# A change to a kernel

A Trainium2 kernel in raw Bass. Each change is traced through the code before it is run; then its result is given, and at the end why.

## The inputs

From the reference program:

~~~python
kernel_name = 'mk_macaron_d2_jaxref_r8_976b86'
~~~

The reference program's inputs, by name, type and shape:

~~~text
L0_attn_x: float32 [2, 1024, 128]
L0_attn_Wi: float32 [256, 128]
L0_attn_bi: float32 [128]
L0_attn_Wf: float32 [256, 128]
L0_attn_bf: float32 [128]
L0_attn_Wg: float32 [256, 128]
L0_attn_bg: float32 [128]
L0_attn_Wo: float32 [256, 128]
L0_attn_bo: float32 [128]
L0_attn_Weg: float32 [128, 128]
L0_attn_beg: float32 [128]
L0_attn_gamma: float32 [128]
L0_attn_beta: float32 [128]
L0_ffn_Wqkv: float32 [6, 128, 3072]
L0_ffn_q_scale: float32 [6, 64]
L0_ffn_k_scale: float32 [6, 64]
L0_ffn_Wo: float32 [6, 1024, 128]
L0_ffn_ln_g: float32 [6, 128]
L0_ffn_ln_b: float32 [6, 128]
L0_ffn_W1: float32 [6, 128, 682]
L0_ffn_b1: float32 [6, 682]
L0_ffn_W2: float32 [6, 341, 128]
L0_ffn_b2: float32 [6, 128]
L1_attn_weight_qkv: float32 [128, 384]
L1_attn_out_w: float32 [128, 128]
L1_attn_out_b: float32 [128]
L1_ffn_wg1: float32 [128, 32]
L1_ffn_bg1: float32 [32]
L1_ffn_wg2: float32 [32, 40]
L1_ffn_bg2: float32 [40]
L1_ffn_We: float32 [20, 128, 128]
L1_ffn_be: float32 [20, 128]
~~~

## The kernel

This version passes the check below. Parts that the changes do not touch are left out, as marked.

~~~python
from contextlib import ExitStack
import numpy as np
import concourse.bass as bass
from concourse import mybir
F32 = mybir.dt.float32
F16 = mybir.dt.float16
BF16 = mybir.dt.bfloat16
I32 = mybir.dt.int32
ALU = mybir.AluOpType
ACT = mybir.ActivationFunctionType
AX = mybir.AxisListType
P = 128
B, T = 2, 1024
NT = T // P
DEPTH, HEADS, DH, WIN = 6, 16, 64, 32
# ... lines 16 to 19 left out
INNER = HEADS * DH
FF = int(P * 4 * 2 / 3)
FFC = [(0, 128), (128, 128), (256, FF - 256)]
PAD = WIN + 1
# ... lines 24 to 27 left out
NEWTON = 12
NEG = -1e30
LV = 9
CH = 16
ROUND = 8 * CH
EXPERTS, TOPK, GH = 20, 2, 32
def rope_tables():
# ... lines 35 to 41 left out
    scale = (base[None, :] ** power[:, None]).astype(np.float32)
    scale = np.concatenate([scale, scale], -1)
# ... lines 44 to 54 left out
def rsqrt_steps(dve, done, at, v, y, t, least, add, between={}):
    k = 0
    def step(instruction):
        nonlocal k
        k += 1
        instruction.then_inc(done, 1)
        if k in between:
            between[k]()
        dve.wait_ge(done, at + k)
    step(dve.tensor_scalar(v, v, add, least, ALU.add, ALU.max))
    step(dve.tensor_scalar(y.bitcast(I32), v.bitcast(I32), 1, None, ALU.logical_shift_right))
    step(dve.tensor_scalar(y.bitcast(I32), y.bitcast(I32), -1.0, RSQRT_SEED, ALU.mult, ALU.add))
    for _ in range(3):
        step(dve.tensor_tensor(t, y, y, ALU.mult))
        step(dve.scalar_tensor_tensor(out=t, in0=t, scalar=-0.5, in1=v, op0=ALU.mult, op1=ALU.mult))
        step(dve.scalar_tensor_tensor(out=y, in0=t, scalar=1.5, in1=y, op0=ALU.add, op1=ALU.mult))
    assert k == NEWTON
# ... lines 72 to 84 left out
    def sb(name, shape, dt=F32):
        return ctx.enter_context(nc.sbuf_tensor(name, shape, dt))
# ... lines 87 to 89 left out
    def sem(name):
        if not held:
            ctx.callback(give_back)
        held.append(nc.alloc_semaphore(name=name))
        return held[-1]
# ... lines 95 to 98 left out
def load_phase(nc, c, d):
    with ExitStack() as ctx:
        sb, ps, sem = scope(nc, ctx)
        xt = sb("xt", [P, B * NT, P])
        rows = sb("rows", [P, P])
# ... lines 104 to 106 left out
        x_in, cleared, rows_in, mask_in, rest_in = sem("x_in"), sem("cleared"), sem("rows_in"), sem("mask_in"), sem("rest_in")
        ident_done, x_turned, rows_turned, copied, swapped = (
            sem("ident_done"), sem("x_turned"), sem("rows_turned"), sem("copied"), sem("swapped"))
        single = ["L0_attn_bi", "L0_attn_bf", "L0_attn_bo", "L0_attn_bg", "L0_attn_beg", "L0_attn_gamma", "L0_attn_beta", "L1_attn_out_b"]
        c.col = {name: DEPTH * LV + i for i, name in enumerate(single)}
        with nc.Block() as block:
            @block.gpsimd
            def _(pool):
                pool.memset(c.ident[:, :], 0.0).then_inc(ident_done, 1)
                pool.memset(rows[:, :], 0.0).then_inc(cleared, 1)
# ... lines 117 to 121 left out
                pool.tensor_copy(c.identb[:, :], c.ident[:, :]).then_inc(copied, 1)
                pool.memset(c.xA[:, :, 0:PAD], 0.0).then_inc(cleared, 1)
                pool.memset(c.xB[:, :, 0:PAD], 0.0).then_inc(cleared, 1)
                pool.memset(c.xA[:, :, PAD + T:], 0.0).then_inc(cleared, 1)
                pool.memset(c.ones[:, :], 1.0).then_inc(cleared, 1)
# ... lines 127 to 135 left out
            def _(act):
                act.wait_ge(cleared, 1)
                with nc.allow_non_contiguous_dma(reason="short vectors"):
# ... lines 139 to 141 left out
                    for name, row, s, w in layered:
                        act.dma_start(rows[row:DEPTH * LV:LV, 0:w], d[name][:, s:s + w]).then_inc(rows_in, 16)
# ... lines 144 to 151 left out
                for g in range(4):
                    b, t = g // 2, (g % 2) * 4
                    act.copy(c.X[:, b, PAD + t * P:PAD + (t + 4) * P], turned[g][:, :, :].rearrange("f t p -> f (t p)")).then_inc(copied, 1)
                act.wait_ge(rows_turned, 1)
                act.copy(c.cols[:, :], turned_rows[:, :]).then_inc(copied, 1)
            @block.vector
            def _(dve):
                dve.wait_ge(rest_in, 16 * 3)
                for i in range(2):
                    halves = [c.qks[:, j, :].rearrange("p (l a d) -> p l a d", a=2, d=DH // 2) for j in (i, 2 + i)]
                    for a in range(2):
                        dve.tensor_copy(halves[1][:, :, a, :], halves[0][:, :, 1 - a, :]).then_inc(swapped, 1)
            @block.tensor
            def _(pe):
# ... lines 166 to 172 left out
                pe.transpose(turned_rows[:, :], rows[:, :], c.ident[:, :]).then_inc(rows_turned, 1)
def norm_phase(nc, c, name, src, dst, affine=None):
    NGR = B * NG
    with ExitStack() as ctx:
        sb, ps, sem = scope(nc, ctx)
# ... lines 178 to 184 left out
        back = [ps(f"{name}back{g}", [P, 4 * P]) for g in range(NGR)]
        tok_ready, stat, aggr, var_ready, newton = sem(name + "tok_ready"), sem(name + "stat"), sem(name + "aggr"), sem(name + "var_ready"), sem(name + "newton")
        xn_ready, back_ready, out_done = sem(name + "xn_ready"), sem(name + "back_ready"), sem(name + "out_done")
        place = [(g // NG, PAD + (g % NG) * GT) for g in range(NGR)]
        with nc.Block() as block:
            @block.tensor
            def _(pe):
                for g, (b, s) in enumerate(place):
                    for j in range(4):
                        last = pe.transpose(tok[g][:, j, :], src[:, b, s + j * P:s + (j + 1) * P], c.ident[:, :])
                    last.then_inc(tok_ready, 1)
                for g in range(NGR):
                    pe.wait_ge(xn_ready, 4 * (g + 1))
                    for j in range(4):
                        last = pe.transpose(back[g][:, j * P:(j + 1) * P], xn[:, g, j, :], c.ident[:, :])
                    last.then_inc(back_ready, 1)
            @block.vector
            def _(dve):
                for g in range(NGR):
                    dve.wait_ge(tok_ready, g + 1)
                    for j in range(4):
                        dve.bn_stats(stats[:, g, j, :], tok[g][:, j, :]).then_inc(stat, 1)
# ... lines 207 to 213 left out
                rsqrt_steps(dve, newton, 0, var[:, :], rstd[:, :], tmp[:, :], 0.0, 1e-5)
# ... lines 215 to 219 left out
            def _(act):
                for g, (b, s) in enumerate(place):
                    act.wait_ge(back_ready, g + 1)
                    if affine:
                        gain, offset = (c.cols[:, c.col[x]:c.col[x] + 1] for x in affine)
                        act.activation(dst[:, b, s:s + GT], back[g][:, :], ACT.Identity, bias=offset, scale=gain).then_inc(out_done, 1)
                    else:
                        act.copy(dst[:, b, s:s + GT], back[g][:, :]).then_inc(out_done, 1)
def residual_phase(nc, c, name, scale):
    with ExitStack() as ctx:
        _, _, sem = scope(nc, ctx)
        done = sem(name)
        with nc.Block() as block:
            @block.vector
            def _(dve):
                for b in range(B):
                    dve.scalar_tensor_tensor(out=c.X[:, b, PAD:PAD + T], in0=c.xA[:, b, PAD:PAD + T], scalar=scale, in1=c.X[:, b, PAD:PAD + T],
                                             op0=ALU.mult, op1=ALU.add).then_inc(done, 1)
QUADS = HEADS // 4
TILES = B * NT
GROUP = 2
GCOLS = GROUP * P
GROUPS = TILES // GROUP
class TransformerSemaphores:
    def __init__(self, sem, nm):
# ... lines 245 to 248 left out
        self.table, self.cleared = sem(nm + "_table"), sem(nm + "_cleared")
# ... lines 250 to 252 left out
        self.q_ssq, self.k_ssq, self.newton = sem(nm + "_q_ssq"), sem(nm + "_k_ssq"), sem(nm + "_newton")
        self.q_sum, self.k_sum, self.q_scaled, self.k_scaled = (
            sem(nm + "_q_sum"), sem(nm + "_k_sum"), sem(nm + "_q_scaled"), sem(nm + "_k_scaled"))
        self.q_turned, self.k_turned, self.qt_ready, self.kt_ready, self.k_moved = (
# ... lines 257 to 259 left out
        self.summed = sem(nm + "_summed")
        self.inverted, self.p_scaled, self.p_turned, self.pt_ready = (
            sem(nm + "_inverted"), sem(nm + "_p_scaled"), sem(nm + "_p_turned"), sem(nm + "_pt_ready"))
        self.v_done, self.v_ready, self.pv_done = sem(nm + "_v_done"), sem(nm + "_v_ready"), sem(nm + "_pv_done")
# ... lines 264 to 271 stand in the diff
def tile_place(n):
    layer, rest = divmod(n, TILES)
    b, t = divmod(rest, NT)
    return layer, b, t
def group_place(g):
    layer, b, t = tile_place(GROUP * g)
    return layer, b, t * P
def tensor_program(pe, c, s, N):
    bank = c.bank
    qk = [bank[:, h * 512:(h + 1) * 512] for h in range(2)]
# ... lines 282 to 288 stand in the diff
        pe.wait_ge(s.xq_ready, 2 * n + 2)
        if n:
            pe.wait_ge(s.k_prod, 2 * n)
        for h in range(2):
            last = pe.matmul(qk[h], c.xq[n % 4][:, :], c.Wqk[layer % 2][:, h * 512:(h + 1) * 512], start=True, stop=True)
        last.then_inc(s.q_done, 1)
    def project_k(n):
        layer = tile_place(n)[0]
        pe.wait_ge(s.q_prod, 2 * n + 2)
        for h in range(2):
            last = pe.matmul(qk[h], c.xq[n % 4][:, :], c.Wqk[layer % 2][:, INNER + h * 512:INNER + (h + 1) * 512], start=True, stop=True)
        last.then_inc(s.k_done, 1)
    def turn_q(n):
        pe.wait_ge(s.q_scaled, n + 1)
        if n:
# ... lines 304 to 317 stand in the diff
        pe.wait_ge(s.kt_ready, 4 * n + 4)
        pe.wait_ge(s.k_moved, 2 * n + 2)
        for h in range(2):
            pe.matmul(sc[:, h * 512:(h + 1) * 512], c.identb[:, :], c.mask[:, t, :].unsqueeze(1).to_broadcast([P, 8, KEYS]),
                      start=True, stop=False, skip_group_check=True)
        for pair in range(PAIRS):
            for w in range(NW):
                last = pe.matmul(sc[WIN * w:WIN * w + WIN, pair * 2 * KEYS:(pair + 1) * 2 * KEYS],
# ... lines 326 to 329 left out
    def values(n, w):
        layer = tile_place(n)[0]
        pe.wait_ge(s.wvo_ready, 4 * (layer + 1))
        if w == 0 and n:
            pe.wait_ge(s.v_ready, 4 * n)
            before, j = divmod(n + 1, TILES)
            if before + 1 < N // TILES and 6 <= j < 8:
# ... lines 337 to 346 stand in the diff
        last.then_inc(s.v_done, 1)
# ... lines 348 to 354 stand in the diff
            last = pe.transpose(vp[:, quad * P:(quad + 1) * P], c.probs[n % 2][:, quad, pc, :, :].rearrange("p h j -> p (h j)"),
                                c.ident[:, :])
        last.then_inc(s.p_turned, 1)
    def attend(n):
        pe.wait_ge(s.v_ready, 4 * n + 4)
        pe.wait_ge(s.pt_ready, 2 * n + 2)
        if n:
            pe.wait_ge(s.x_done, n)
        first = NW * (n % 2)
        for pc in range(2):
            for quad in range(QUADS):
                for w in range(NW):
                    slot = (first + w - 1 + pc) % (2 * NW)
                    last = pe.matmul(o[WIN * w:WIN * w + WIN, 0:P], c.PT[:, pc, quad * P + WIN * w:quad * P + WIN * w + WIN],
                                     c.Vw[:, slot, quad * P:(quad + 1) * P],
                                     start=(pc == 0 and quad == 0), stop=(pc == 1 and quad == QUADS - 1), skip_group_check=True)
        last.then_inc(s.pv_done, 1)
    def turn_output(n):
        pe.wait_ge(s.o_ready, n + 1)
        pe.transpose(o[:, P:2 * P], c.at[:, :], c.ident[:, :]).then_inc(s.o_turned, 1)
    def turn_weights(layer, half):
# ... lines 376 to 380 left out
        for k in range(HALF):
            pair = half * HALF + k
            last = pe.transpose(vp[:, k * P:(k + 1) * P], c.Wv[:, pair * P:(pair + 1) * P], c.ident[:, :])
        last.then_inc(s.wv_turned, 1)
    def join_weights(layer, hq):
# ... lines 386 to 389 left out
        rows = slice(64 * par, 64 * par + 64)
        for quad in range(QUADS):
            pair = 2 * quad + hq // 2
            last = pe.matmul(vp[:, quad * P:(quad + 1) * P], c.WvT[rows, pair, :], c.Wo[rows, pair, :], start=True, stop=True)
        last.then_inc(s.wvo_done, 1)
# ... lines 395 to 476 stand in the diff
                turn_weights(layer + 1, j - 6)
            else:
                join_weights(layer + 1, j - 8)
def vector_program(dve, c, s, N):
# ... lines 481 to 487 stand in the diff
        return a.rearrange("p (h a d) -> p h a d", a=2, d=DH // 2)[:, :, ::-1, :]
    def rotate(i, n, prod):
# ... lines 490 to 525 stand in the diff
        dve.tensor_reduce(c.mx[:, :], sc.rearrange("p (h j) -> p h j", j=KEYS), AX.X, ALU.max).then_inc(s.max_done, 1)
        dve.wait_ge(s.max_done, n + 1)
        if n >= 2:
            dve.wait_ge(s.p_turned, 2 * (n - 1))
        for pc in range(2):
            dve.tensor_tensor(c.probs[n % 2][:, :, pc, :, :],
                              sc.rearrange("p (q h a j) -> p q h a j", h=4, a=2, j=WIN)[:, :, :, pc, :],
                              c.mx[:, :].rearrange("p (q h) -> p q h", h=4).unsqueeze(3).to_broadcast([P, QUADS, 4, WIN]),
                              ALU.subtract).then_inc(s.centred, 1)
    def row_sums(n):
        dve.wait_ge(s.exp_done, n + 1)
        if n >= 2:
            dve.wait_ge(s.inverted, n - 1)
        dve.tensor_reduce(c.rsum[n % 2][:, :].rearrange("p (q h) -> p q h", h=4),
                          c.probs[n % 2][:, :, :, :, :].rearrange("p q a h j -> p q h a j"), AX.XY, ALU.add).then_inc(s.summed, 1)
    def invert(n):
        dve.wait_ge(s.summed, n + 1)
        if n >= 2:
            dve.wait_ge(s.p_scaled, 2 * (n - 1))
        dve.reciprocal(c.rinv[n % 2][:, :], c.rsum[n % 2][:, :]).then_inc(s.inverted, 1)
    def residual(n):
        layer, b, t = tile_place(n)
        at = PAD + t * P
        dve.wait_ge(s.o_turned, n + 1)
# ... lines 550 to 570 stand in the diff
        dve.wait_ge(s.f_lin, g + 1)
# ... lines 572 to 578 stand in the diff
    def finish(g):
        layer, b, at = group_place(g)
        k = layer * LV + 2
# ... lines 582 to 614 stand in the diff
    fa, fb = bank[:, 3072:3584], bank[:, 3584:4096]
    def square_q(n):
        act.wait_ge(s.q_done, n + 1)
        if n:
            act.wait_ge(s.q_ssq, n)
        act.activation(c.sq[:, 0:INNER], qk, ACT.Square).then_inc(s.q_sq, 1)
    def square_k(n):
        act.wait_ge(s.k_done, n + 1)
        if n:
            act.wait_ge(s.k_ssq, n)
        act.activation(c.sq[:, INNER:], qk, ACT.Square).then_inc(s.k_sq, 1)
    def take_q(n):
        if n:
            act.wait_ge(s.scored, n)
        for half in range(2):
            act.wait_ge(s.q_turned, 2 * n + half + 1)
            act.copy(c.QT[:, half * HALF:(half + 1) * HALF, :],
                     sc[:, half * 512:(half + 1) * 512].rearrange("p (k m) -> p k m", m=P)).then_inc(s.qt_ready, 1)
    def take_k(n):
        act.wait_ge(s.k_moved, 2 * n + 2)
        for half in range(2):
            act.wait_ge(s.k_turned, 2 * n + half + 1)
            for par in range(2):
                rows = slice(64 * par, 64 * par + 64)
                act.copy(c.KT[n % 2][rows, half * HALF:(half + 1) * HALF, par, WIN:],
                         sc[rows, half * 512:(half + 1) * 512].rearrange("p (k m) -> p k m", m=P)).then_inc(s.kt_ready, 1)
    def exponent(n):
        act.wait_ge(s.centred, 2 * n + 2)
        pr = c.probs[n % 2][:, :, :, :, :].rearrange("p q a h j -> p (q a h j)")
        act.activation(pr, pr, ACT.Exp).then_inc(s.exp_done, 1)
    def take_values(n, w):
        act.wait_ge(s.v_done, 4 * n + w + 1)
        if n:
            act.wait_ge(s.pv_done, n)
        act.copy(c.Vw[:, NW * (n % 2) + w, :], vp).then_inc(s.v_ready, 1)
    def take_probs(n, pc):
        act.wait_ge(s.p_turned, 2 * n + pc + 1)
        if n:
            act.wait_ge(s.pv_done, n)
        act.copy(c.PT[:, pc, :], vp).then_inc(s.pt_ready, 1)
    def take_output(n):
        act.wait_ge(s.pv_done, n + 1)
        if n:
            act.wait_ge(s.o_turned, n)
        act.copy(c.at[:, :], o[:, 0:P]).then_inc(s.o_ready, 1)
# ... lines 660 to 669 left out
    def scale(g):
        layer = group_place(g)[0]
        act.wait_ge(s.f_flipped, g + 1)
# ... lines 673 to 730 stand in the diff
        if layer >= 2:
            pool.wait_ge(s.k_prod, 2 * TILES * (layer - 1))
        scale = c.qks[:, 2 * (i % 2) + i // 2, layer * DH:(layer + 1) * DH]
        pool.tensor_tensor(c.rl[layer % 2][:, i, :].rearrange("p (t d) -> p t d", d=DH), c.rope[:, i, :, :],
                           scale.unsqueeze(1).to_broadcast([P, NT, DH]), ALU.mult).then_inc(s.table, 1)
    def shift(n):
        layer, b, t = tile_place(n)
        at = PAD + t * P
        if layer:
            pool.wait_ge(s.f_x, GROUPS * (layer - 1) + (n % TILES) // GROUP + 1)
        if n >= 4:
            pool.wait_ge(s.v_done, 4 * (n - 3))
        pool.tensor_copy(c.xq[n % 4][0:64, :], c.xA[0:64, b, at:at + P]).then_inc(s.xq_ready, 1)
        pool.wait_ge(s.xq_ready, 2 * n + 1)
        pool.tensor_copy(c.xq[n % 4][64:P, :], c.xA[64:P, b, at - 1:at - 1 + P]).then_inc(s.xq_ready, 1)
        pool.wait_ge(s.xq_ready, 2 * n + 2)
    def move_k(n):
        if n:
            pool.wait_ge(s.kt_ready, 4 * n)
        if n >= 2:
            pool.wait_ge(s.scored, n - 1)
        for par in range(2):
            rows = slice(64 * par, 64 * par + 64)
            if n % NT == 0:
                pool.memset(c.KT[n % 2][rows, :, par, 0:WIN], 0.0).then_inc(s.k_moved, 1)
            else:
                pool.tensor_copy(c.KT[n % 2][rows, :, par, 0:WIN], c.KT[1 - n % 2][rows, :, par, P:]).then_inc(s.k_moved, 1)
# ... lines 758 to 775 stand in the diff
        for pc in range(2):
            pr = c.probs[n % 2][:, :, pc, :, :]
            pool.tensor_tensor(pr, pr, c.rinv[n % 2][:, :].rearrange("p (q h) -> p q h", h=4).unsqueeze(3).to_broadcast([P, QUADS, 4, WIN]),
                               ALU.mult).then_inc(s.p_scaled, 1)
    def shift_rows(g):
        layer, b, at = group_place(g)
        pool.wait_ge(s.x_done, GROUP * (g + 1))
        if g:
            pool.wait_ge(s.f_rows, g)
        at += PAD
        pool.tensor_copy(c.fx[0:64, :], c.xB[0:64, b, at:at + GCOLS]).then_inc(s.fx_ready, 1)
        pool.wait_ge(s.fx_ready, 2 * g + 1)
        pool.tensor_copy(c.fx[64:P, :], c.xB[64:P, b, at - 1:at - 1 + GCOLS]).then_inc(s.fx_ready, 1)
        pool.wait_ge(s.fx_ready, 2 * g + 2)
# ... lines 790 to 818 stand in the diff
    for layer in range(N // TILES):
        if layer >= 2:
            sp.wait_ge(s.k_done, TILES * (layer - 1))
        sp.dma_start(c.Wqk[layer % 2][:, :], c.d["L0_ffn_Wqkv"][layer, :, 0:2 * INNER]).then_inc(s.weights_in[layer % 2], 16)
        if layer:
            sp.wait_ge(s.wvo_done, 4 * layer)
        sp.dma_start(c.Wv[:, :], c.d["L0_ffn_Wqkv"][layer, :, 2 * INNER:]).then_inc(s.stage_in, 16)
# ... lines 826 to 828 left out
        w1, w2 = c.W1[layer % 2], c.W2[layer % 2]
# ... lines 830 to 837 left out
def transformer(nc, c, nm):
    norm_phase(nc, c, nm + "n", c.X, c.xA)
    with ExitStack() as ctx:
        sb, ps, sem = scope(nc, ctx)
        c.rl = [sb(f"rl{i}" + nm, [P, 4, NT * DH]) for i in range(2)]
        c.Wqk = [sb(f"Wqk{i}" + nm, [P, 2 * INNER]) for i in range(2)]
        c.Wvo = [sb(f"Wvo{i}" + nm, [P, 4, QUADS * P]) for i in range(2)]
        c.Wv, c.Wo, c.WvT = sb("Wv" + nm, [P, INNER]), sb("Wo" + nm, [P, PAIRS, P]), sb("WvT" + nm, [P, PAIRS, P])
# ... lines 846 to 853 stand in the diff
        c.KT = [sb(f"KT{i}" + nm, [P, PAIRS, 2, WIN + P]) for i in range(2)]
        c.Vw = sb("Vw" + nm, [P, 2 * NW, QUADS * P])
        c.probs = [sb(f"probs{i}" + nm, [P, QUADS, 2, 4, WIN]) for i in range(2)]
        c.PT = sb("PT" + nm, [P, 2, QUADS * P])
        c.at = sb("at" + nm, [P, P])
        c.fx, c.fxnT = sb("fx" + nm, [P, GCOLS]), sb("fxnT" + nm, [P, GCOLS])
# ... lines 860 to 866 stand in the diff
        with nc.Block() as block:
            @block.sync
            def _(sp):
# ... lines 870 to 887 left out
def recurrence_phase(nc, c):
    with ExitStack() as ctx:
        sb, ps, sem = scope(nc, ctx)
# ... lines 891 to 893 left out
        bias = sb("gate_bias", [1, 5, P])
# ... lines 895 to 905 left out
        w_in, zeroed, w_split, table_loaded = sem("r_w_in"), sem("r_zeroed"), sem("r_w_split"), sem("r_table_loaded")
# ... lines 907 to 911 left out
        with nc.Block() as block:
            @block.sync
            def _(sp):
                for i, g in enumerate(GATES):
                    sp.dma_start(Wg[:, i, :, :], c.d[f"L0_attn_W{g}"].rearrange("(a p) n -> p a n", p=P)).then_inc(w_in, 16)
                    sp.dma_start(bias[:, i, :], c.d[f"L0_attn_b{g}"].rearrange("(a n) -> a n", a=1)).then_inc(w_in, 16)
                sp.dma_start(bias[:, 4, :], c.d["L0_attn_beg"].rearrange("(a n) -> a n", a=1)).then_inc(w_in, 16)
# ... lines 919 to 936 left out
        def tensor_steps(pe, it, first_round):
            def project(j, at, which):
                gate, part = which // 2, which % 2
# ... lines 940 to 986 left out
        with nc.Block() as block:
# ... lines 988 to 991 left out
            def _(act):
                act.activation(c.scrap[:, :], c.ones[:, 0:1], ACT.Exp).then_inc(table_loaded, 1)
        with nc.Fori(0, T // ROUND) as it:
            with nc.Block() as block:
# ... lines 996 to 999 left out
                def _(act):
                    for n in range(ROUND):
# ... lines 1002 to 1006 left out
                        act.activation(es[:, :, :].rearrange("p g b -> p (g b)"), s_bank[j][:, s * 2 * B:(s + 1) * 2 * B],
                                       ACT.Exp, scale=-1.0).then_inc(es_ready, 1)
                        act.wait_ge(o_done, n + 1)
                        act.activation(eo[:, :], o_bank[j][:, s * B:(s + 1) * B], ACT.Exp, scale=-1.0).then_inc(eo_ready, 1)
# ... lines 1011 to 1013 left out
                        act.activation(ex[:, :], e_bank[j][:, s * B:(s + 1) * B], ACT.Exp).then_inc(ex_ready, 1)
                @block.vector
                def _(dve):
                    for n in range(ROUND):
# ... lines 1018 to 1022 left out
                        dve.tensor_scalar(sg[:, :, :], es[:, :, :], 1.0, None, ALU.add).then_inc(sg_done, 1)
# ... lines 1024 to 1060 left out
                def _(pool):
                    for k in range(ROUND // CH):
                        pool.wait_ge(h_ready, (k + 1) * CH)
                        at = it * ROUND + (PAD + k * CH)
# ... lines 1065 to 1069 left out
def experts_phase(nc, c, nm):
    E, N16 = EXPERTS, B * NT
    EP = E + 8 - TOPK
    with ExitStack() as ctx:
        sb, ps, sem = scope(nc, ctx)
# ... lines 1075 to 1077 left out
        lg, pb, gates = sb("lg" + nm, [P, N16, E]), sb("pb" + nm, [P, N16, EP]), sb("gates" + nm, [P, N16, EP])
# ... lines 1079 to 1084 left out
        with ExitStack() as low:
# ... lines 1086 to 1088 left out
            w_in, small_in, h_done, gelu, logits = (sem(nm + x) for x in ("w_in", "small_in", "h_done", "gelu", "logits"))
# ... lines 1090 to 1163 left out
        with ExitStack() as low:
# ... lines 1165 to 1170 left out
            with nc.Block() as block:
# ... lines 1172 to 1205 left out
                def _(dve):
                    def add(b, t, n):
                        dve.wait_ge(turned, n + 1)
                        at = PAD + t * P
                        dve.scalar_tensor_tensor(out=c.X[:, b, bass.ds(at, P)], in0=o_ps[:, 0:P], scalar=0.5,
                                                 in1=c.X[:, b, bass.ds(at, P)], op0=ALU.mult, op1=ALU.add).then_inc(added, 1)
                    def body(b, t, n, before):
                        dve.tensor_copy(gates_now[b][:, :], gates[:, bass.ds(b * NT + t, 1), 0:E].rearrange("p n e -> p (n e)")).then_inc(gates_taken, 1)
                        dve.wait_ge(gates_taken, n + 1)
                        for e in range(E):
# ... lines 1216 to 1219 left out
                            gate, z, acc = gates_now[b][:, e:e + 1], z_ps[:, e * P:(e + 1) * P], y[b][e % 2][:, :]
# ... lines 1221 to 1226 left out
def full_attention_phase(nc, c):
    BAND = P // 4
    with ExitStack() as ctx:
        sb, ps, sem = scope(nc, ctx)
# ... lines 1231 to 1240 left out
        part = lambda i, n=1: bank[:, i * 512:(i + n) * 512]
        w_in, rounded, made, evacuated, turned_w = sem("fa_w_in"), sem("fa_rounded"), sem("fa_made"), sem("fa_evacuated"), sem("fa_turned_w")
        with nc.Block() as block:
# ... lines 1244 to 1248 left out
            def _(dve):
# ... lines 1250 to 1254 left out
                for lo in (0, P - BAND):
                    rows = slice(lo, lo + BAND)
# ... lines 1257 to 1259 left out
            def _(pe):
# ... lines 1261 to 1265 left out
                for n in range(B * NT):
                    if n % 4 == 0:
                        pe.wait_ge(evacuated, n // 4 + 1)
                    at = PAD + (n % NT) * P
# ... lines 1270 to 1276 left out
            def _(act):
                for what in range(2):
                    for g in range(4):
                        act.wait_ge(made, 4 * what + g + 1)
                        act.activation((qT, kT)[what][:, g // 2, (g % 2) * GT:(g % 2 + 1) * GT], part(4 * what + g), ACT.Copy,
                                       scale=(float(P) ** -0.5, 1.0)[what]).then_inc(evacuated, 1)
# ... lines 1283 to 1288 left out
        inverted, normed, p_turned, pt_ready = sem("fa_inverted"), sem("fa_normed"), sem("fa_p_turned"), sem("fa_pt_ready")
# ... lines 1290 to 1292 left out
        with nc.Block() as block:
# ... lines 1294 to 1308 left out
            def _(pe):
# ... lines 1310 to 1323 left out
                def attend(b, t, n):
                    pe.wait_ge(pt_ready, n + 1 + 1)
                    pe.wait_ge(y_ready, n + 1)
                    for k in range(NT):
                        last = pe.matmul(y_ps[:, 0:P], V[:, b * NT + k, :], pT[b][:, k * P:(k + 1) * P], start=(k == 0), stop=(k == NT - 1))
                    last.then_inc(y_done, 1)
# ... lines 1330 to 1344 left out
            def _(dve):
# ... lines 1346 to 1350 left out
                def rest(t, more):
# ... lines 1352 to 1357 left out
                    for b in range(B):
# ... lines 1359 to 1362 left out
                        at = t * P + PAD
                        bias = c.cols[:, c.col["L1_attn_out_b"]:c.col["L1_attn_out_b"] + 1]
# ... lines 1365 to 1368 left out
            def _(act):
                act.activation(c.scrap[:, :], c.ones[:, 0:1], ACT.Exp).then_inc(turned_w, 1)
                def exponent(b, t, n):
                    act.wait_ge(negated, n + 1)
                    if not is_zero(t):
                        act.wait_ge(p_turned, n)
                    act.activation(pr[b][:, :], s_ps[b], ACT.Exp, bias=mx[b][:, 0:1], accum_out=sm[b][:, 0:1]).then_inc(exped, 1)
# ... lines 1376 to 1388 left out
        sb, ps, sem = scope(nc, ctx)
# ... lines 1390 to 1417 left out
        sb, ps, sem = scope(nc, ctx)
# ... lines 1419 to 1423 left out
        c.X, c.xA, c.xB = (sb(x, [P, B, PAD + T + CH]) for x in ("X", "xA", "xB"))
        c.ident, c.identb = sb("ident", [P, P]), sb("identb", [P, P], BF16)
        c.ones, c.scrap = sb("ones", [P, P]), sb("scrap", [P, 1])
        c.cols = sb("cols", [P, P])
# ... lines 1428 to 1468 left out
~~~

## The check

Each version is built for the chip and then run in the instruction-level simulator with its race detector on. The run must end, and the outputs must be finite and agree with the reference within bounds. A version can fail by a data race, a semaphore race, a deadlock, NaN or inf, wrong values, a read of memory that it has not written, or a refusal by the build. The simulator fills memory that was never written with NaN and refuses most reads of bytes that still belong to an earlier tile.

## Change 1, to the kernel above

~~~diff
--- before.py
+++ after.py
@@ -264,8 +264,8 @@
         self.o_ready, self.o_turned, self.x_done = sem(nm + "_o_ready"), sem(nm + "_o_turned"), sem(nm + "_x_done")
         self.fx_ready, self.f_rows, self.f_stat, self.f_aggr = (
             sem(nm + "_fx_ready"), sem(nm + "_f_rows"), sem(nm + "_f_stat"), sem(nm + "_f_aggr"))
-        self.f_var, self.f_newton, self.f_xn, self.f_flipped = (
-            sem(nm + "_f_var"), sem(nm + "_f_newton"), sem(nm + "_f_xn"), sem(nm + "_f_flipped"))
+        self.f_var, self.table_loaded, self.f_xn, self.f_flipped = (
+            sem(nm + "_f_var"), sem(nm + "_table_loaded"), sem(nm + "_f_xn"), sem(nm + "_f_flipped"))
         self.f_xnT, self.f_gate, self.f_gelu, self.f_lin = (
             sem(nm + "_f_xnT"), sem(nm + "_f_gate"), sem(nm + "_f_gelu"), sem(nm + "_f_lin"))
         self.f_prod, self.f_out, self.f_x = sem(nm + "_f_prod"), sem(nm + "_f_out"), sem(nm + "_f_x")
@@ -282,7 +282,6 @@
     vp, o = bank[:, 1024:1536], bank[:, 1536:2048]
     sc = bank[:, 2048:3072]
     fa, fb = bank[:, 3072:3584], bank[:, 3584:4096]
-    t1 = c.t1
     def project_q(n):
         layer = tile_place(n)[0]
         pe.wait_ge(s.weights_in[layer % 2], 16 * (layer // 2 + 1))
@@ -304,14 +303,14 @@
             pe.wait_ge(s.centred, 2 * n)
         for half in range(2):
             for k in range(half * HALF, (half + 1) * HALF):
-                last = pe.transpose(sc[:, k * P:(k + 1) * P], t1[:, k * P:(k + 1) * P], c.ident[:, :])
+                last = pe.transpose(sc[:, k * P:(k + 1) * P], c.t1[n % 2][:, k * P:(k + 1) * P], c.ident[:, :])
             last.then_inc(s.q_turned, 1)
     def turn_k(n):
         pe.wait_ge(s.k_scaled, n + 1)
         for half in range(2):
             pe.wait_ge(s.qt_ready, 2 * n + half + 1)
             for k in range(half * HALF, (half + 1) * HALF):
-                last = pe.transpose(sc[:, k * P:(k + 1) * P], t1[:, INNER + k * P:INNER + (k + 1) * P], c.ident[:, :])
+                last = pe.transpose(sc[:, k * P:(k + 1) * P], c.t1[n % 2][:, INNER + k * P:INNER + (k + 1) * P], c.ident[:, :])
             last.then_inc(s.k_turned, 1)
     def score(n):
         layer, b, t = tile_place(n)
@@ -337,10 +336,10 @@
                 pe.wait_ge(s.wv_ready, 2 * (before + 1) + j - 5)
             if before + 1 < N // TILES and 8 <= j < 12:
                 pe.wait_ge(s.wvo_ready, 4 * (before + 1) + j - 7)
-        if w == 1 or w == 3:
+        if w == 1:
+            pe.wait_ge(s.pt_ready, 2 * n + 2)
+        if w >= 2:
             pe.wait_ge(s.v_ready, 4 * n + w)
-        if w == 2:
-            pe.wait_ge(s.pt_ready, 2 * n + 2)
         for hq in range(4):
             last = pe.matmul(vp[WIN * hq:WIN * hq + WIN, :], c.xq[n % 4][:, WIN * w:WIN * w + WIN], c.Wvo[layer % 2][:, hq, :],
                              start=True, stop=True)
@@ -348,7 +347,7 @@
     def turn_probs(n, pc):
         pe.wait_ge(s.p_scaled, 2 * n + pc + 1)
         if pc == 0:
-            pe.wait_ge(s.v_ready, 4 * n + 2)
+            pe.wait_ge(s.v_ready, 4 * n + 1)
         else:
             pe.wait_ge(s.pt_ready, 2 * n + 1)
         for quad in range(QUADS):
@@ -395,82 +394,82 @@
     def rows(g):
         pe.wait_ge(s.fx_ready, 2 * g + 2)
         if g:
-            pe.wait_ge(s.f_x, g)
+            pe.wait_ge(s.f_prod, 3 * g)
         for j in range(GROUP):
-            last = pe.transpose(fa[:, j * P:(j + 1) * P], c.fx[:, j * P:(j + 1) * P], c.ident[:, :])
+            last = pe.transpose(fb[:, j * P:(j + 1) * P], c.fx[:, j * P:(j + 1) * P], c.ident[:, :])
         last.then_inc(s.f_rows, 1)
     def back(g):
         pe.wait_ge(s.f_xn, GROUP * (g + 1))
+        if g:
+            pe.wait_ge(s.f_x, g)
         for j in range(GROUP):
-            last = pe.transpose(fa[:, GCOLS + j * P:GCOLS + (j + 1) * P], c.fxn[:, j, :], c.ident[:, :])
+            last = pe.transpose(fa[:, j * P:(j + 1) * P], c.fxn[:, j, :], c.ident[:, :])
         last.then_inc(s.f_flipped, 1)
     def gates(g):
         layer = group_place(g)[0]
         pe.wait_ge(s.expand_in[layer % 2], 48 * (layer // 2 + 1))
         pe.wait_ge(s.f_xnT, g + 1)
-        if g:
-            pe.wait_ge(s.f_prod, 3 * g)
         for i, (at, w) in enumerate(FFC):
-            out = (fb[0:w, 0:GCOLS], fb[0:w, GCOLS:], fa[0:w, 0:GCOLS])[i]
+            out = (fb[0:w, 0:GCOLS], fb[0:w, GCOLS:], fa[0:w, GCOLS:])[i]
             last = pe.matmul(out, c.W1[layer % 2][:, FF + at:FF + at + w], c.fxnT[:, :], start=True, stop=True)
         last.then_inc(s.f_gate, 1)
     def lins(g):
         layer = group_place(g)[0]
         pe.wait_ge(s.f_gelu, 3 * g + 3)
         for i, (at, w) in enumerate(FFC):
-            out = (fb[0:w, 0:GCOLS], fb[0:w, GCOLS:], fa[0:w, GCOLS:])[i]
+            out = (fb[0:w, 0:GCOLS], fb[0:w, GCOLS:], fa[0:w, 0:GCOLS])[i]
             last = pe.matmul(out, c.W1[layer % 2][:, at:at + w], c.fxnT[:, :], start=True, stop=True)
         last.then_inc(s.f_lin, 1)
     def contract(g):
         layer = group_place(g)[0]
         pe.wait_ge(s.f_prod, 3 * g + 3)
         for i, (at, w) in enumerate(FFC):
-            last = pe.matmul(fa[:, 0:GCOLS], c.W2[layer % 2][0:w, i, :], c.fh[0:w, i, :], start=(i == 0), stop=(i == 2))
+            last = pe.matmul(fa[:, GCOLS:], c.W2[layer % 2][0:w, i, :], c.fh[0:w, i, :], start=(i == 0), stop=(i == 2))
         last.then_inc(s.f_out, 1)
     for half in range(2):
         turn_weights(0, half)
     for hq in range(4):
         join_weights(0, hq)
     G = N // GROUP
-    for i in range(N + 6):
+    for i in range(N + 7):
         new, now, old, last = i, i - 1, i - 2, i - 3
         even, g = i % 2 == 0, (i - 4) // 2
         layer, j = divmod(i, TILES)
         if new < N:
             project_q(new)
+        if 0 <= old < N:
+            values(old, 0)
+        if 0 <= last < N:
+            turn_output(last)
+        if not even and 0 <= g < G:
+            gates(g)
+        if 0 <= old < N:
+            turn_probs(old, 0)
+        if new < N:
+            project_k(new)
         if 0 <= now < N:
             turn_q(now)
-        if 0 <= last < N:
-            attend(last)
         if 0 <= old < N:
-            values(old, 0)
+            turn_probs(old, 1)
+        if even and 0 <= g < G:
+            rows(g)
+        if 0 <= old < N:
+            values(old, 1)
         if 0 <= now < N:
             turn_k(now)
-        if 0 <= last < N:
-            turn_output(last)
+        if even and 0 <= g - 1 < G:
+            contract(g - 1)
         if 0 <= old < N:
-            values(old, 1)
-        if even and 0 <= g - 1 < G:
-            lins(g - 1)
-        if not even and 0 <= g < G:
-            back(g)
-        if new < N:
-            project_k(new)
-        if 0 <= old < N:
-            turn_probs(old, 0)
+            values(old, 2)
+            values(old, 3)
         if 0 <= now < N:
             score(now)
         if 0 <= old < N:
-            turn_probs(old, 1)
-            values(old, 2)
-        if even and 0 <= g - 1 < G:
-            contract(g - 1)
+            attend(old)
         if not even and 0 <= g < G:
-            gates(g)
-        if 0 <= old < N:
-            values(old, 3)
+            lins(g)
         if even and 0 <= g < G:
-            rows(g)
+            back(g)
         if layer + 1 < N // TILES and 6 <= j < 12:
             pe.wait_ge(s.v_ready, 4 * (old + 1))
             if j < 8:
@@ -481,7 +480,7 @@
     bank = c.bank
     qk, o, sc = bank[:, 0:1024], bank[:, 1536:2048], bank[:, 2048:3072]
     fa, fb = bank[:, 3072:3584], bank[:, 3584:4096]
-    t1, t2, sq = c.t1, c.t2, c.sq
+    t2, sq = c.t2, c.sq
     def heads(a):
         return a.rearrange("p (h d) -> p h d", d=DH)
     def swapped(a):
@@ -490,36 +489,40 @@
         layer, b, t = tile_place(n)
         part = slice(i * INNER, (i + 1) * INNER)
         table = c.rl[layer % 2]
-        dve.tensor_tensor(heads(t1[:, part]), heads(qk), table[:, 2 * i, t * DH:(t + 1) * DH].unsqueeze(1).to_broadcast([P, HEADS, DH]),
+        dve.tensor_tensor(heads(c.t1[n % 2][:, part]), heads(qk), table[:, 2 * i, t * DH:(t + 1) * DH].unsqueeze(1).to_broadcast([P, HEADS, DH]),
                           ALU.mult).then_inc(prod, 1)
-        dve.tensor_tensor(t2[:, part].rearrange("p (h a d) -> p h a d", a=2, d=DH // 2), swapped(qk),
+        dve.tensor_tensor(t2[:, :].rearrange("p (h a d) -> p h a d", a=2, d=DH // 2), swapped(qk),
                           table[:, 2 * i + 1, t * DH:(t + 1) * DH].rearrange("p (a d) -> p a d", a=2).unsqueeze(1)
                           .to_broadcast([P, HEADS, 2, DH // 2]), ALU.mult).then_inc(prod, 1)
     def rotate_q(n):
         dve.wait_ge(s.table, 4 * (tile_place(n)[0] + 1))
         dve.wait_ge(s.q_sq, n + 1)
         if n:
-            dve.wait_ge(s.q_turned, 2 * n)
-            dve.wait_ge(s.q_sum, n)
+            dve.wait_ge(s.k_sum, n)
+        if n >= 2:
+            dve.wait_ge(s.q_turned, 2 * (n - 1))
         rotate(0, n, s.q_prod)
     def rotate_k(n):
         dve.wait_ge(s.k_sq, n + 1)
-        if n:
-            dve.wait_ge(s.k_turned, 2 * n)
-            dve.wait_ge(s.k_sum, n)
+        dve.wait_ge(s.q_sum, n + 1)
+        if n >= 2:
+            dve.wait_ge(s.k_turned, 2 * (n - 1))
         rotate(1, n, s.k_prod)
     def squares_q(n):
         if n:
             dve.wait_ge(s.newton, NEWTON * n)
         dve.tensor_reduce(c.ssq[:, 0:HEADS], heads(sq[:, 0:INNER]), AX.X, ALU.add).then_inc(s.q_ssq, 1)
     def squares_k(n):
-        dve.tensor_reduce(c.ssq[:, HEADS:], heads(sq[:, INNER:]), AX.X, ALU.add).then_inc(s.k_ssq, 1)
-    def norms(n):
-        dve.wait_ge(s.q_ssq, n + 1)
-        dve.wait_ge(s.k_ssq, n + 1)
+        dve.tensor_reduce(c.ssq[:, HEADS:2 * HEADS], heads(sq[:, INNER:]), AX.X, ALU.add).then_inc(s.k_ssq, 1)
+    def norms(n, g):
+        if n < N:
+            dve.wait_ge(s.q_ssq, n + 1)
+            dve.wait_ge(s.k_ssq, n + 1)
+        if g is not None:
+            dve.wait_ge(s.f_var, g + 1)
         if n:
-            dve.wait_ge(s.q_scaled, n)
-            dve.wait_ge(s.k_scaled, n)
+            dve.wait_ge(s.q_scaled, min(n, N))
+            dve.wait_ge(s.k_scaled, min(n, N))
         rsqrt_steps(dve, s.newton, n * NEWTON, c.ssq[:, :], c.rnorm[:, :], c.ntmp[:, :], 1e-24, 0.0)
     def largest(n):
         dve.wait_ge(s.scored, n + 1)
@@ -550,21 +553,19 @@
         if layer:
             dve.wait_ge(s.fx_ready, 2 * (GROUPS * layer - GROUPS + (n % TILES) // GROUP + 1 + (t < NT - 1)))
         dve.tensor_tensor(c.xB[:, b, at:at + P], o[:, P:2 * P], c.xA[:, b, at:at + P], ALU.add).then_inc(s.x_done, 1)
-    def normalise(g):
+    def statistics(g):
         dve.wait_ge(s.f_rows, g + 1)
         for j in range(GROUP):
-            dve.bn_stats(c.fstat[:, j, :], fa[:, j * P:(j + 1) * P]).then_inc(s.f_stat, 1)
+            dve.bn_stats(c.fstat[:, j, :], fb[:, j * P:(j + 1) * P]).then_inc(s.f_stat, 1)
         for j in range(GROUP):
             dve.wait_ge(s.f_stat, GROUP * g + j + 1)
             dve.bn_aggr(c.fmv[:, j, :], c.fstat[:, j, :]).then_inc(s.f_aggr, 1)
-        dve.wait_ge(s.f_aggr, GROUP * (g + 1))
-        dve.tensor_copy(c.fvar[:, :], c.fmv[:, :, 1]).then_inc(s.f_var, 1)
-        dve.wait_ge(s.f_var, g + 1)
-        rsqrt_steps(dve, s.f_newton, g * NEWTON, c.fvar[:, :], c.frstd[:, :], c.ftmp[:, :], 0.0, 1e-5)
+    def normalise(g, n):
+        dve.wait_ge(s.newton, NEWTON * (n + 1))
         if g:
             dve.wait_ge(s.f_flipped, g)
         for j in range(GROUP):
-            dve.tensor_scalar(c.fxn[:, j, :], fa[:, j * P:(j + 1) * P], c.fmv[:, j, 0:1], c.frstd[:, j:j + 1],
+            dve.tensor_scalar(c.fxn[:, j, :], fb[:, j * P:(j + 1) * P], c.fmv[:, j, 0:1], c.rnorm[:, 2 * HEADS + j:2 * HEADS + j + 1],
                               ALU.subtract, ALU.mult).then_inc(s.f_xn, 1)
     def multiply(g):
         layer = group_place(g)[0]
@@ -572,7 +573,7 @@
         if g:
             dve.wait_ge(s.f_out, g)
         for i, (at, w) in enumerate(FFC):
-            lin = (fb[0:w, 0:GCOLS], fb[0:w, GCOLS:], fa[0:w, GCOLS:])[i]
+            lin = (fb[0:w, 0:GCOLS], fb[0:w, GCOLS:], fa[0:w, 0:GCOLS])[i]
             k = layer * LV + 3 + i
             dve.scalar_tensor_tensor(out=c.fh[0:w, i, :], in0=lin, scalar=c.cols[0:w, k:k + 1], in1=c.fg[0:w, i, :],
                                      op0=ALU.add, op1=ALU.mult).then_inc(s.f_prod, 1)
@@ -582,33 +583,36 @@
         dve.wait_ge(s.f_out, g + 1)
         if at + GCOLS < T:
             dve.wait_ge(s.xq_ready, 2 * GROUP * (g + 1) + 2)
-        dve.scalar_tensor_tensor(out=c.xA[:, b, PAD + at:PAD + at + GCOLS], in0=fa[:, 0:GCOLS], scalar=c.cols[:, k:k + 1],
+        dve.scalar_tensor_tensor(out=c.xA[:, b, PAD + at:PAD + at + GCOLS], in0=fa[:, GCOLS:], scalar=c.cols[:, k:k + 1],
                                  in1=c.xB[:, b, PAD + at:PAD + at + GCOLS], op0=ALU.add, op1=ALU.add).then_inc(s.f_x, 1)
     G = N // GROUP
-    for i in range(N + 6):
+    for i in range(N + 7):
         new, now, old, last = i, i - 1, i - 2, i - 3
         even, g = i % 2 == 0, (i - 4) // 2
-        if new < N:
-            rotate_q(new)
-            squares_q(new)
-        if 0 <= last < N:
-            residual(last)
+        if 0 <= old < N:
+            row_sums(old)
+            invert(old)
         if even and 0 <= g - 1 < G:
             multiply(g - 1)
         if new < N:
+            rotate_q(new)
+        if 0 <= last < N:
+            residual(last)
+        if new < N:
+            squares_q(new)
             rotate_k(new)
+        if even and 0 <= g < G:
+            statistics(g)
+        if new < N:
+            squares_k(new)
+        if new < N or even and 0 <= g < G:
+            norms(new, g if even and 0 <= g < G else None)
         if 0 <= now < N:
             largest(now)
+        if even and 0 <= g < G:
+            normalise(g, new)
         if even and 0 <= g - 1 < G:
             finish(g - 1)
-        if new < N:
-            squares_k(new)
-            norms(new)
-        if 0 <= now < N:
-            row_sums(now)
-            invert(now)
-        if even and 0 <= g < G:
-            normalise(g)
 def scalar_program(act, c, s, N):
     bank = c.bank
     qk, vp, o, sc = bank[:, 0:1024], bank[:, 1024:1536], bank[:, 1536:2048], bank[:, 2048:3072]
@@ -673,58 +677,64 @@
         if g:
             act.wait_ge(s.f_lin, g)
         k = layer * LV
-        act.activation(c.fxnT[:, :], fa[:, GCOLS:], ACT.Identity, bias=c.cols[:, k + 1:k + 2], scale=c.cols[:, k:k + 1]).then_inc(s.f_xnT, 1)
+        act.activation(c.fxnT[:, :], fa[:, 0:GCOLS], ACT.Identity, bias=c.cols[:, k + 1:k + 2], scale=c.cols[:, k:k + 1]).then_inc(s.f_xnT, 1)
     def gelu(g):
         layer = group_place(g)[0]
         act.wait_ge(s.f_gate, g + 1)
         if g:
             act.wait_ge(s.f_prod, 3 * g)
         for i, (at, w) in enumerate(FFC):
-            gate = (fb[0:w, 0:GCOLS], fb[0:w, GCOLS:], fa[0:w, 0:GCOLS])[i]
+            gate = (fb[0:w, 0:GCOLS], fb[0:w, GCOLS:], fa[0:w, GCOLS:])[i]
             k = layer * LV + 6 + i
             act.activation(c.fg[0:w, i, :], gate, ACT.Gelu, bias=c.cols[0:w, k:k + 1]).then_inc(s.f_gelu, 1)
+        act.activation(c.scrap[:, :], c.ones[:, 0:1], ACT.Exp).then_inc(s.table_loaded, 1)
+    def variance(g, n):
+        act.wait_ge(s.f_aggr, GROUP * (g + 1))
+        act.wait_ge(s.newton, NEWTON * n)
+        act.activation(c.ssq[:, 2 * HEADS:], c.fmv[:, :, 1], ACT.Identity, bias=c.eps[:, :]).then_inc(s.f_var, 1)
     for half in range(2):
         take_weights(0, half)
     for hq in range(4):
         keep_weights(0, hq)
     G = N // GROUP
-    for i in range(N + 6):
+    for i in range(N + 7):
         new, now, old, last = i, i - 1, i - 2, i - 3
         even, g = i % 2 == 0, (i - 4) // 2
         layer, j = divmod(i, TILES)
-        if new < N:
-            square_q(new)
-        if 0 <= now < N:
-            take_q(now)
-        if 0 <= last < N:
-            take_output(last)
         if 0 <= old < N:
-            take_values(old, 0)
-        if 0 <= now < N:
-            take_k(now)
-        if 0 <= old < N:
-            take_values(old, 1)
+            exponent(old)
         if not even and 0 <= g < G:
             scale(g)
         if new < N:
+            square_q(new)
+        if 0 <= old < N:
+            take_values(old, 0)
+            take_probs(old, 0)
+        if new < N:
             square_k(new)
+        if 0 <= now < N:
+            take_q(now)
         if 0 <= old < N:
-            take_probs(old, 0)
             take_probs(old, 1)
+            take_values(old, 1)
+        if 0 <= now < N:
+            take_k(now)
+        if even and 0 <= g < G:
+            variance(g, new)
+        if 0 <= old < N:
             take_values(old, 2)
-        if 0 <= now < N:
-            exponent(now)
+            take_values(old, 3)
+        if not even and 0 <= g < G:
+            gelu(g)
         if 0 <= old < N:
-            take_values(old, 3)
+            take_output(old)
         if layer + 1 < N // TILES and 6 <= j < 12:
             if j < 8:
                 take_weights(layer + 1, j - 6)
             else:
                 keep_weights(layer + 1, j - 8)
-        if not even and 0 <= g < G:
-            gelu(g)
 def pool_program(pool, c, s, N):
-    t1, t2 = c.t1, c.t2
+    t2 = c.t2
     def heads(a):
         return a.rearrange("p (h d) -> p h d", d=DH)
     def tables(layer, i):
@@ -758,18 +768,22 @@
             pool.wait_ge(s.k_moved, 2 * n + par + 1)
     def add_q(n):
         pool.wait_ge(s.q_prod, 2 * n + 2)
-        pool.tensor_tensor(t1[:, 0:INNER], t1[:, 0:INNER], t2[:, 0:INNER], ALU.add).then_inc(s.q_sum, 1)
+        t1 = c.t1[n % 2][:, 0:INNER]
+        pool.tensor_tensor(t1, t1, t2[:, :], ALU.add).then_inc(s.q_sum, 1)
     def add_k(n):
         pool.wait_ge(s.k_prod, 2 * n + 2)
-        pool.tensor_tensor(t1[:, INNER:], t1[:, INNER:], t2[:, INNER:], ALU.add).then_inc(s.k_sum, 1)
+        t1 = c.t1[n % 2][:, INNER:]
+        pool.tensor_tensor(t1, t1, t2[:, :], ALU.add).then_inc(s.k_sum, 1)
     def norm_q(n):
         pool.wait_ge(s.newton, NEWTON * (n + 1))
         pool.wait_ge(s.q_sum, n + 1)
-        pool.tensor_tensor(heads(t1[:, 0:INNER]), heads(t1[:, 0:INNER]), c.rnorm[:, 0:HEADS].unsqueeze(2).to_broadcast([P, HEADS, DH]),
+        t1 = heads(c.t1[n % 2][:, 0:INNER])
+        pool.tensor_tensor(t1, t1, c.rnorm[:, 0:HEADS].unsqueeze(2).to_broadcast([P, HEADS, DH]),
                            ALU.mult).then_inc(s.q_scaled, 1)
     def norm_k(n):
         pool.wait_ge(s.k_sum, n + 1)
-        pool.tensor_tensor(heads(t1[:, INNER:]), heads(t1[:, INNER:]), c.rnorm[:, HEADS:].unsqueeze(2).to_broadcast([P, HEADS, DH]),
+        t1 = heads(c.t1[n % 2][:, INNER:])
+        pool.tensor_tensor(t1, t1, c.rnorm[:, HEADS:2 * HEADS].unsqueeze(2).to_broadcast([P, HEADS, DH]),
                            ALU.mult).then_inc(s.k_scaled, 1)
     def norm_probs(n):
         pool.wait_ge(s.inverted, n + 1)
@@ -790,29 +804,32 @@
     for buf in c.KT:
         pool.memset(buf[:, :, :, :], 0.0).then_inc(s.cleared, 1)
     pool.memset(c.Vw[:, :, :], 0.0).then_inc(s.cleared, 1)
-    pool.wait_ge(s.cleared, 3)
+    pool.memset(c.ssq[:, :], 1.0).then_inc(s.cleared, 1)
+    pool.memset(c.eps[:, :], 1e-5).then_inc(s.cleared, 1)
+    pool.wait_ge(s.cleared, 5)
     shift(0)
     for i in range(4):
         tables(0, i)
     G = N // GROUP
-    for i in range(N + 6):
+    for i in range(N + 7):
         new, now, old, last = i, i - 1, i - 2, i - 3
         even, g = i % 2 == 0, (i - 4) // 2
         layer, j = divmod(i, TILES)
-        if 0 <= now < N:
-            move_k(now)
+        if 0 <= old < N:
+            norm_probs(old)
+        if even and 0 <= g < G:
+            shift_rows(g)
         if new < N:
             add_q(new)
-        if even and 0 <= g < G:
-            shift_rows(g)
         if new + 1 < N:
             shift(new + 1)
         if new < N:
             add_k(new)
+        if new < N:
+            move_k(new)
+        if new < N:
             norm_q(new)
             norm_k(new)
-        if 0 <= now < N:
-            norm_probs(now)
         if layer + 1 < N // TILES and 8 <= j < 12:
             tables(layer + 1, j - 8)
 def sync_program(sp, c, s, N):
@@ -846,8 +863,10 @@
         c.W1 = [sb(f"W1{i}" + nm, [P, 2 * FF]) for i in range(2)]
         c.W2 = [sb(f"W2{i}" + nm, [P, 3, P]) for i in range(2)]
         c.xq = [sb(f"xq{i}" + nm, [P, P]) for i in range(4)]
-        c.t1, c.t2, c.sq = (sb(x + nm, [P, 2 * INNER]) for x in ("t1", "t2", "sq"))
-        c.ssq, c.rnorm, c.ntmp = (sb(x + nm, [P, 2 * HEADS]) for x in ("ssq", "rnorm", "ntmp"))
+        c.t1 = [sb(f"t1{i}" + nm, [P, 2 * INNER]) for i in range(2)]
+        c.t2, c.sq = sb("t2" + nm, [P, INNER]), sb("sq" + nm, [P, 2 * INNER])
+        c.ssq, c.rnorm, c.ntmp = (sb(x + nm, [P, 2 * HEADS + GROUP]) for x in ("ssq", "rnorm", "ntmp"))
+        c.eps = sb("eps" + nm, [P, 1])
         c.mx = sb("mx" + nm, [P, HEADS])
         c.rsum, c.rinv = ([sb(f"{x}{i}" + nm, [P, HEADS]) for i in range(2)] for x in ("rsum", "rinv"))
         c.QT = sb("QT" + nm, [P, PAIRS, P])
@@ -860,7 +879,6 @@
         c.fxn = sb("fxn" + nm, [P, GROUP, P])
         c.fg, c.fh = sb("fg" + nm, [P, 3, GCOLS]), sb("fh" + nm, [P, 3, GCOLS])
         c.fstat, c.fmv = sb("fstat" + nm, [P, GROUP, 6]), sb("fmv" + nm, [P, GROUP, 2])
-        c.fvar, c.frstd, c.ftmp = (sb(x + nm, [P, GROUP]) for x in ("fvar", "frstd", "ftmp"))
         c.bank = ps("banks" + nm, [P, 8 * 512])
         s = TransformerSemaphores(sem, nm)
         N = DEPTH * TILES
~~~

### Trace

1. Hunks in order.
   - Semaphores: `f_newton` goes, `table_loaded` comes.
   - PE: `t1` becomes `c.t1[n % 2]`. In the `vp` chain, `values` w=1 now waits `pt_ready`, w>=2 waits `v_ready`, and `turn_probs` pc 0 waits `v_ready` 4n+1.
   - PE FFN: `rows` moves to `fb`, `back` to `fa` low, the third gate to `fa` high, the third lin to `fa` low, and `contract` to `fa` high. The loop becomes N+7 trips in a new order.
   - DVE: `t2` is half as wide, the rotation waits change, `ssq[:, HEADS:2*HEADS]` is used, and `norms(n, g)` serves both norms. `normalise` is split into `statistics` and `normalise(g, n)`, with a new order.
   - ACT: `fxnT` is read from `fa` low, a dummy Exp follows `gelu`, `variance` is new, and the order changes.
   - Pool: `t1`/`t2` indexing changes, `ssq` and `eps` get memsets with `cleared` 5, and the order changes.
   - Allocations: two `t1`, a smaller `t2`, `ssq`/`rnorm`/`ntmp` of 34 columns, and `eps`. `fvar`, `frstd` and `ftmp` are dropped.

2. `vp` chain for tile n. PE issues values 0, probs 0, probs 1, then values 1, 2, 3. The waits are `v_ready` 4n, `v_ready` 4n+1, `pt_ready` 2n+1, `pt_ready` 2n+2, `v_ready` 4n+2 and 4n+3. ACT drains in the same order: `take_values(old, 0)`, `take_probs` 0, `take_probs` 1, `take_values` 1, 2, 3. Each overwrite of the bank waits for the copy just before it.

3. `t2` is now shared by q and k. Can `rotate_k` overwrite it before Pool has added q? `dve.wait_ge(s.q_sum, n + 1)` stops that. The next `rotate_q` waits `k_sum` n. `t1[n % 2]` at n=2 waits `q_turned` 2, both halves of tile 0, and k waits `k_turned` 2. Closed on both operands.

4. `qk` bank: `project_k(n)` waits `q_prod` 2n+2, which follows `q_sq` n+1 inside `rotate_q`. `project_q` waits `k_prod` 2n, which follows `k_sq`. ACT and DVE do not meet in that bank, because the rotation waits for the square.

5. FFN banks. `rows(g)` writes `fb` after `f_prod` 3g, so `multiply(g-1)` has read all its lins. `back(g)` waits `f_x` g, so `finish(g-1)` has left `fa`. `gates(g)` waits `f_xnT` g+1, which follows `scale` reading `fa` low and, through `f_xn`, `normalise` reading `fb`. `lins` waits `f_gelu` 3g+3 and `contract` waits `f_prod` 3g+3. No pair of engines is left in one bank.

6. `o` bank: `attend(n)` waits `x_done` n, `take_output` waits `pv_done` n+1, and `turn_output` waits `o_ready` n+1. `PT` is rewritten after `pv_done` n. These are ordered.

7. New names: `ssq` columns 32 and 33 are read by `norms(0, None)` before any variance. `memset(c.ssq[:, :], 1.0)` precedes `pool.wait_ge(s.cleared, 5)`, which precedes `tables`. DVE passes `s.table` >= 4 first, so the columns hold 1.0. `eps` precedes the same wait, and `variance` follows it through `f_aggr`.

8. Circular wait in a middle even trip, i=6, g=1? DVE does `multiply(0)`, `rotate_q(6)`, `residual(3)`. Pool `shift_rows(1)` needs `x_done` 4, just supplied, then runs `add_q(6)`. DVE `rotate_k(6)` needs `q_sum` 7. PE `rows(1)` needs `fx_ready` 4 and `f_prod` 3. DVE `statistics(1)` runs, ACT `variance(1, 6)` needs `f_aggr` 4 and `newton` 72. Trips 0 to 5 gave 6 * 12 = 72. `norms(6, 1)` then needs `f_var` 2. It progresses.

9. Pool `move_k(6)` needs `kt_ready` 24, from `take_k(5)` in ACT's trip 6. That needs `turn_k(5)` with `k_scaled` 6, from Pool's trip 5. Neither ACT nor PE needs Pool's `norm_q(6)` first.

10. Last trips. N = DEPTH * TILES = 6 * 16 = 96, G = 48, and i runs 0 to 102. `norms(new, ...)` is called when `new < N or even and 0 <= g < G`.
   - i = 0 to 95: 96 calls, `newton` = 1152.
   - i = 96: even, g = 46, called with base 96 * 12 = 1152, ending at 1164.
   - i = 97: odd and new is not below 96, so the call is skipped and `newton` stays 1164.
   - i = 98: even, g = 47 < 48, so `variance(47, 98)` and `norms(98, 47)` are both called.

11. Does something make up the skipped trip? `variance` does `act.wait_ge(s.newton, NEWTON * n)` with n = 98, which is 1176. The semaphore is at 1164. Only `rsqrt_steps` through `norms` raises `newton` in the printed code, and exactly 12 per call (`assert k == NEWTON`). `min(n, N)` in `norms` clamps the scaled waits but not the newton base.

12. DVE at i = 98: `norms(98, 47)` first waits `f_var` 48. Its 48th increment is the one from `variance(47, 98)`, behind ACT's wait for 1176. ACT waits for DVE and DVE for ACT. Even without the ACT wait, DVE's first step would wait for 98 * 12 + 1 = 1177 with the count at 1165. PE then waits in `back(47)` for `f_xn` 96, which never comes.

13. Is the stall reached? At i = 96, `variance(46, 96)` waits 1152, exactly what is present, and `norms(96, 46)` waits `q_scaled` 96, from tile 95. `normalise(46, 96)` waits 12 * 97 = 1164, present. Trip 97 has no newton wait. So the pipeline reaches i = 98.

14. Remaining places. `table_loaded` has no printed waiter. `probs`: `largest(n)` waits `p_turned` 2(n-1). SBUF: `t1`, `t2` and `sq` go from 24 KiB to 28 KiB per partition; the full total cannot be formed from the printed allocations. The new operands are SBUF for Pool, and ACT and DVE alone read PSUM, matching the rule on GpSimd on the Trainium skill's PSUM page.

15. Weighing. The double-buffered rotation and the bank swaps are ordered. The newton count is one call short at trip 98 on every schedule, since the skip at odd trip 97 is fixed in the Python loop. The forecast is a deadlock in the first transformer's drain, with ACT on `newton` 1176 and DVE on `f_var` 48. Tight SBUF space is the smaller alternative.

Verdict before the run: it deadlocks (chance of passing: 3 in 100).

### Result

The version deadlocked.

~~~text
DeadlockException: Deadlock detected!
simulate(): machine quiescent with 6 timeline(s) still parked — deadlock:
  Core 0: ACT waits for DVE, DVE waits for ACT.
  The program has branches, so an instruction said to be still to come may never run.
  Core 0: ACT is stuck at I-28553 (Activation, kernel.py:694): a_newton (Sem121) is 1164 and must be >= 1176. DVE I-23925 (TensorScalarPtr, kernel.py:64) would add 1, but comes 1 instruction after I-23924, where DVE is stuck; 11 more instructions would add to it.
  Core 0: DVE is stuck at I-23924 (EventSemaphore, just before kernel.py:64): a_f_var (Sem150) is 47 and must be >= 48. ACT I-28553 (Activation, kernel.py:694) would add 1, but ACT is stuck at it.
  Core 0: PE is stuck at I-17505 (EventSemaphore, just before kernel.py:406): a_f_xn (Sem152) is 94 and must be >= 96. DVE I-23951 (TensorScalarPtr, kernel.py:568) would add 1, but comes 14 instructions after I-23924, where DVE is stuck; 1 more instruction would add to it.
  Core 0: PL is stuck at I-28577 (EventSemaphore, just before kernel.py:96): barrier_Pool_Activation_PE_DVE_SP_gather (Sem96) is 1 and must be >= 4. ACT I-28568 (Drain, just after kernel.py:690) would add 1, but comes 11 instructions after I-28553, where ACT is stuck; 174 more instructions would add to it.
  Core 0: SP is stuck at I-28575 (EventSemaphore): barrier_Pool_Activation_PE_DVE_SP_release (Sem97) is 0 and must be >= 1. PL I-28578 (EventSemaphore, just before kernel.py:96) would add 4, but comes 1 instruction after I-28577, where PL is stuck; 43 more instructions would add to it.
~~~

## Trying a fix

Steps 10 to 12 already found this. ACT (line 694) holds `a_newton` at 1164 against 1176 for `variance(47, 98)`, and DVE holds `a_f_var` at 47 against 48: `norms` skipped trip 97. A repair can supply those 12 counts before trip 98; calling `norms` in every trip through N+2 keeps all bases valid.

~~~diff
--- before.py
+++ after.py
@@ -606,5 +606,5 @@
         if new < N:
             squares_k(new)
-        if new < N or even and 0 <= g < G:
+        if new < N + 3:
             norms(new, g if even and 0 <= g < G else None)
         if 0 <= now < N:
~~~

Trips 0 to 98 now each add 12, so `newton` is 1176 before `variance(47, 98)`, and DVE's base there agrees. The extra call in trip 97 rewrites `rnorm`; `k_scaled` 96 covers Pool, and `residual(94)` waits a turn that PE issues after `back(46)`, hence after `f_xn` 94. Trip 99 makes no call. No memory is added. The remaining risk is wrong values or a later phase that the deadlock hid. Chance of passing: 88 in 100.

The patched version passed the check.

The pass confirms that one call of `norms` in each trip through 98 satisfies the counts, and that no later phase hid another failure in the simulator; the patched version was not run on a chip. The patch cures the fault. It gives up little: trip 97 runs one reciprocal-root chain whose result nobody uses. The other places to mend are the base in `norms` and the waits in `normalise` and `variance`, which could count calls instead.

## Why change 1 failed

The rule is arithmetic in the code: a wait above every increment that can precede it never ends. A chip would hang as well, since its engines synchronise only through semaphores. Before the change a separate `f_newton`, based on `g * NEWTON` with one run per group, protected the FFN norm, while `newton` advanced only for tiles below N.

The trace in hindsight. The forecast was right, by the right cause. Steps 10 to 12 decided it, and the passage of trip 96 in step 13 matches the message and the code. The runs settle the SBUF space left open in steps 14 and 15, where allocations were left out: this version built and ran. The patched version's simulator pass fits the orderings closed in steps 2 to 9, without settling them for a chip.

To carry over. When two uses of a routine are merged under one counting semaphore and the call becomes conditional, count the calls actually made through the drain trips and compare them with every wait computed from the loop index. Look first at the trip after a skipped one.
